# A change to a kernel

A Trainium2 kernel in raw Bass. Each change is traced through the code before it is run; then its result is given, and at the end why.

## The kernel

This version passes the check below. Lines that stand in the diff are not repeated here, as marked.

~~~python
import concourse.bass as bass
from concourse import mybir
from contextlib import ExitStack
def cond_resid_kernel(nc: bass.Bass, a, out):
    f32, f32r = mybir.dt.float32, mybir.dt.float32r
    ALU, ACT, AX = mybir.AluOpType, mybir.ActivationFunctionType, mybir.AxisListType
    B, C, L = a["x"].shape
    GROUP = a["W0"].shape[0]
    TAPS = a["W0"].shape[1] // C
    G = C // GROUP
    PH = C // GROUP
    N = L // PH
    BLK = (PH + TAPS - 1) // PH
    HALO = BLK // 2
    K = a["e0"].shape[0]
    KI = K + 1
    DMA = 16
    ODD = 2
    ctx = ExitStack()
    with ctx:
        def sb(name, shape, dt=f32):
            return ctx.enter_context(nc.sbuf_tensor(name, shape, dt))
        def sem(name):
            return ctx.enter_context(nc.semaphore(name))
        x_in = sb("x_in", [C, ODD, L])
        x_ch = sb("x_ch", [C, PH, N])
        x_ph = sb("x_ph", [C, G, N])
        x_hi = sb("x_hi", [C, G, N + 2 * HALO], f32r)
# ... lines 29 to 40 stand in the diff
        mix = [sb(f"mix{l}", [C, B, KI]) for l in range(2)]
# ... lines 42 to 58 stand in the diff
        side = sb("side", [C, 1])
        cw = [sb(f"cw{l}", [C, C]) for l in range(2)]
        w0 = [sb(f"w0_{l}", [C, C]) for l in range(2)]
        w1 = [sb(f"w1_{l}", [C, C]) for l in range(2)]
        w2 = [sb(f"w2_{l}", [C, K]) for l in range(2)]
        b0 = [sb(f"b0_{l}", [C, 1]) for l in range(2)]
        b1 = [sb(f"b1_{l}", [C, 1]) for l in range(2)]
        b2 = [sb(f"b2_{l}", [1, K]) for l in range(2)]
        bias_k = [sb(f"bias_k{l}", [K, C]) for l in range(2)]
        h1 = [sb(f"h1_{l}", [C, B]) for l in range(2)]
        h2 = [sb(f"h2_{l}", [C, B]) for l in range(2)]
        top = [sb(f"top{l}", [B, 1]) for l in range(2)]
        total = [sb(f"total{l}", [B, 1]) for l in range(2)]
        share = [sb(f"share{l}", [B, 1]) for l in range(2)]
        att = [sb(f"att{l}", [B, KI]) for l in range(2)]
# ... lines 74 to 84 stand in the diff
        ident_ready = sem("identity_ready")
        h1_done = sem("hidden1_in_psum")
        h1_ready = sem("hidden1_in_sbuf")
        h2_done = sem("hidden2_in_psum")
        h2_ready = sem("hidden2_in_sbuf")
        score_done = sem("scores_in_psum")
        top_ready = sem("score_maximum_negated")
        exp_ready = sem("exponentials_ready")
        share_ready = sem("one_over_their_sum")
        att_ready = sem("attention_ready")
        diag_ready = sem("attention_on_diagonal")
        att_t_done = sem("attention_transposed_in_psum")
        att_t_ready = sem("attention_transposed_in_sbuf")
        mix_done = sem("mix_third_in_psum")
        mix_copied = sem("mix_third_in_sbuf")
        bias_l_done = sem("layer_bias_in_psum")
        bias_l_ready = sem("layer_bias_in_sbuf")
        ctx_done = sem("context_in_psum")
        ctx_ready = sem("context_bias_in_sbuf")
        masks_ready = sem("spread_and_group_masks")
        bias4_g_ready = sem("bias4_masked_by_group")
        bias4_done = sem("bias4_in_psum")
        bias4_all = sem("bias4_in_sbuf")
        eye_ready = sem("identity_expert_written")
        band_zeroed = sem("band_zeroed")
        band_ready = sem("band_with_residual")
        w_hi_ready = sem("conv_weights_high")
# ... lines 112 to 133 stand in the diff
        x4_moved = sem("x4_moved_to_channel_rows")
        x_joined = sem("x_out_phases_joined")
        x_stored = [sem(f"x_stored{n}") for n in range(ODD)]
        SETUP_LOADS = [(cond_t, a["cond_t"]), (side, a["side"])]
        for l in range(2):
            SETUP_LOADS += [(w0[l], a[f"w0_{l}"]), (w1[l], a[f"w1_{l}"]), (w2[l], a[f"w2_{l}"]),
                            (b0[l], a[f"b0_{l}"]), (b1[l], a[f"b1_{l}"]), (b2[l], a[f"b2_{l}"]),
                            (cw[l], a[f"cw{l}"]), (bias_k[l], a[f"bias_k{l}"])]
        EXPERT_LOADS = 2
        ALL_ZEROED = 2 + 4 * 2
        THIRDS = 3
        THIRD = B * KI // THIRDS
        ALL_LOADED = DMA * (len(SETUP_LOADS) + EXPERT_LOADS)
        def wait(eng, s, value):
            if not (isinstance(value, int) and value <= 0):
                eng.wait_ge(s, value)
        block = ctx.enter_context(nc.Block())
        @block.sync
        def _(sp):
            def load(b, slot):
                sp.dma_start(x_in[:, slot, :], a["x"][b, :, :]).then_inc(x_loaded[slot], DMA)
            def move_x(b):
                for g in range(G):
                    sp.dma_start(x_ph[:, g, :], x_ch[GROUP * g:GROUP * (g + 1), :, :]
                                 ).then_inc(x_moved, DMA)
            def move_x1(b, g):
                sp.wait_ge(x1_ready, G * b + g + 1)
                sp.dma_start(x1_ch[GROUP * g:GROUP * (g + 1), :, :], x1_ph[:, g, :]
                             ).then_inc(x1_moved, DMA)
            def move_x4(b):
                wait(sp, x_joined, b)
                for g in range(G):
                    sp.wait_ge(x4_ready, G * b + g + 1)
                    sp.dma_start(x4_ch[GROUP * g:GROUP * (g + 1), :, :],
# ... lines 168 to 174 stand in the diff
                if whole or b + 3 < B:
                    load(b + 3, (slot + 3) % ODD)
                for g in range(1, G):
                    move_x1(b, g)
                if whole or b >= 1:
                    move_x4(b - 1)
                if whole or b >= 2:
                    store(b - 2, slot)
            def place_taps(l):
# ... lines 184 to 190 stand in the diff
                        sp.dma_start(band[l][rows, ms[0]:ms[-1] + 1, q, :, :],
                                     w[:, first:first + PH * (len(ms) - 1) + 1:PH, :, :]
                                     ).then_inc(taps_placed[l], DMA)
# ... lines 194 to 200 stand in the diff
            for b in range(2):
                step(b, b, whole=False)
            with sp.Fori(1, (B - 4) // 2) as i:
                for odd in range(ODD):
# ... lines 205 to 210 stand in the diff
            store(B - 1, 1)
            for slot in range(ODD):
                sp.wait_ge(x_stored[slot], DMA * B // ODD)
        @block.gpsimd
        def _(pool):
            pool.memset(ident[:, :], 0.0).then_inc(zeroed, 1)
            pool.memset(ones[:, :], 1.0).then_inc(zeroed, 1)
            for h in (x_hi, x_lo, x3_hi, x3_lo):
                for edge in (h[:, :, 0:HALO], h[:, :, N + HALO:N + 2 * HALO]):
                    pool.memset(edge.bitcast(f32), 0.0).then_inc(zeroed, 1)
            for l in range(2):
                pool.memset(band[l][:, :, :, :, :], 0.0).then_inc(band_zeroed, 1)
            pool.wait_ge(zeroed, ALL_ZEROED)
            pool.affine_select(out=ident[:, :], in_=ident[:, :], compare_op=ALU.not_equal, fill=1.0,
                               base=0, pattern=[[-1, C]], channel_multiplier=1
# ... lines 226 to 243 stand in the diff
                nc.scalar.activation(h1[l][:, :], bank[l][:, 0:B], ACT.Gelu, bias=b0[l][:, :]
                                     ).then_inc(h1_ready, 1)
            for l in range(2):
                act.wait_ge(h2_done, l + 1)
                nc.scalar.activation(h2[l][:, :], bank[2 + l][:, 0:B], ACT.Gelu, bias=b1[l][:, :]
                                     ).then_inc(h2_ready, 1)
            for l in range(2):
                act.wait_ge(top_ready, l + 1)
                nc.scalar.activation(att[l][:, 0:K], bank[4 + l][0:B, 0:K], ACT.Exp, bias=top[l][:, :],
                                     accum_out=total[l][:, :]).then_inc(exp_ready, 1)
            def join(b, slot, turn):
                act.wait_ge(x4_moved, DMA * G * (b + 1))
                wait(act, x_stored[slot], DMA * turn)
                nc.scalar.copy(x_out[:, slot, :].rearrange("c (n p) -> c p n", p=PH), x4_ch[:, :, :]
                               ).then_inc(x_joined, 1)
            def evacuate_x1(b):
# ... lines 260 to 296 stand in the diff
            dve.wait_ge(ident_ready, 1)
            nc.vector.tensor_reduce(in_rank[:, :], ident[:, :].rearrange("p (g c) -> p c g", g=G),
                                    AX.X, ALU.add).then_inc(masks_ready, 1)
# ... lines 300 to 308 stand in the diff
            for l in range(2):
                nc.vector.tensor_copy(expert[l][:, K, :], ident[:, :]).then_inc(eye_ready, 1)
                nc.vector.memset(att[l][:, K:KI], 1.0).then_inc(eye_ready, 1)
            dve.wait_ge(s_in, ALL_LOADED)
            for l, to in enumerate((bias1, bias4_ch)):
                dve.wait_ge(ctx_done, l + 1)
                nc.vector.tensor_scalar(to[:, :], bank[6 + l][:, 0:B], side[:, :], None, ALU.add
                                        ).then_inc(ctx_ready, 1)
            dve.wait_ge(ctx_ready, 2)
# ... lines 318 to 342 stand in the diff
                    whole = band[l][:, m, :, :, :].rearrange("r q g o -> r g o q")
                    hi, lo = (w[l][:, m, :, :].rearrange("r g (o q) -> r g o q", q=PH)
                              for w in (w_hi, w_lo))
                    nc.vector.tensor_copy(hi, whole).then_inc(w_hi_ready, 1)
                    dve.wait_ge(w_hi_ready, BLK * l + m + 1)
# ... lines 348 to 354 stand in the diff
                                        ).then_inc(top_ready, 1)
            for l in range(2):
                dve.wait_ge(exp_ready, l + 1)
                nc.vector.reciprocal(share[l][:, :], total[l][:, :]).then_inc(share_ready, 1)
                dve.wait_ge(share_ready, l + 1)
                nc.vector.tensor_scalar(att[l][:, 0:K], att[l][:, 0:K], share[l][:, :], None, ALU.mult
                                        ).then_inc(att_ready, 1)
                dve.wait_ge(att_ready, l + 1)
                dve.wait_ge(eye_ready, 4)
                nc.vector.tensor_tensor(att_diag[l].rearrange("p (b k) -> p b k", k=KI),
                                        att[l][:, :].unsqueeze(1).broadcast_to([B, B, KI]),
                                        ident[0:B, 0:B].unsqueeze(2).broadcast_to([B, B, KI]), ALU.mult
                                        ).then_inc(diag_ready, 1)
            for l in range(2):
                dve.wait_ge(att_t_done, l + 1)
                nc.vector.tensor_copy(att_t[l][:, :], bank[l][0:K, 0:B]).then_inc(att_t_ready, 1)
            for l in range(2):
                for n in range(THIRDS):
                    dve.wait_ge(mix_done, THIRDS * l + n + 1)
                    nc.vector.tensor_copy(
                        mix[l][:, :, :].rearrange("p b k -> p (b k)")[:, n * THIRD:(n + 1) * THIRD],
                        bank[2 + n][:, 0:THIRD]).then_inc(mix_copied, 1)
            for l in range(2):
                dve.wait_ge(bias_l_done, l + 1)
                nc.vector.tensor_copy(bias_l[l][:, :], bank[l][:, 0:B]).then_inc(bias_l_ready, 1)
            dve.wait_ge(bias4_done, 1)
            nc.vector.tensor_copy(bias4[:, :, :].rearrange("p g b -> p (g b)"), bank[7][:, 0:G * B]
                                  ).then_inc(bias4_all, 1)
            dve.wait_ge(mix_copied, 2 * THIRDS)
            dve.wait_ge(bias4_all, 1)
            dve.wait_ge(bias_l_ready, 2)
            def mix_experts(b, l):
                wait(dve, mix_ready, 2 * b + l)
                nc.vector.tensor_tensor(weighted[:, :, :], expert[l][:, :, :],
                                        mix[l][:, b, :].unsqueeze(2).broadcast_to([C, KI, C]),
                                        ALU.mult).then_inc(weighted_ready, 1)
# ... lines 391 to 438 stand in the diff
            for l in range(2):
                nc.tensor.matmul(bank[l][:, 0:B], w0[l][:, :], cond_t[:, :], start=True, stop=True
                                 ).then_inc(h1_done, 1)
            for l in range(2):
                nc.tensor.matmul(bank[6 + l][:, 0:B], cw[l][:, :], cond_t[:, :], start=True, stop=True
                                 ).then_inc(ctx_done, 1)
            for l in range(2):
                pe.wait_ge(h1_ready, l + 1)
                nc.tensor.matmul(bank[2 + l][:, 0:B], w1[l][:, :], h1[l][:, :], start=True, stop=True
                                 ).then_inc(h2_done, 1)
            pe.wait_ge(ident_ready, 1)
            for l in range(2):
                pe.wait_ge(h2_ready, l + 1)
                nc.tensor.matmul(bank[4 + l][0:B, 0:K], h2[l][:, :], w2[l][:, :], start=True, stop=False)
# ... lines 453 to 459 stand in the diff
            for l in range(2):
                pe.wait_ge(h1_ready, l + 1)
                pe.wait_ge(att_ready, l + 1)
                nc.tensor.transpose(bank[l][0:K, 0:B], att[l][:, 0:K], ident[0:B, 0:B]
                                    ).then_inc(att_t_done, 1)
            for l in range(2):
                pe.wait_ge(diag_ready, l + 1)
                for n in range(THIRDS):
                    if l == 0:
                        pe.wait_ge(exp_ready, 2)
                    else:
                        pe.wait_ge(mix_copied, n + 1)
                    nc.tensor.matmul(bank[2 + n][:, 0:THIRD], ones[0:B, :],
                                     att_diag[l][:, n * THIRD:(n + 1) * THIRD], start=True, stop=True
                                     ).then_inc(mix_done, 1)
            for l in range(2):
                pe.wait_ge(att_t_ready, l + 1)
                nc.tensor.matmul(bank[l][:, 0:B], bias_k[l][:, :], att_t[l][:, :], start=True,
                                 stop=True).then_inc(bias_l_done, 1)
# ... lines 479 to 494 stand in the diff
                    elif isinstance(b, int) and b == 1:
                        pe.wait_ge(x1_ready, g + 3)
                    elif not isinstance(b, int) or b >= 2:
                        pe.wait_ge(x4_ready, G * (b - 2) + g + 3)
# ... lines 499 to 508 stand in the diff
                        pe.wait_ge(x4_ready, G * (b - 1) + g + 3)
                    else:
                        pe.wait_ge(x1_ready, G * (b + 1) + g + 3)
# ... lines 512 to 537 stand in the diff
                conv1(b)
                if not isinstance(b, int) or b >= 1:
                    conv4(b - 1)
                middle(b)
            pe.wait_ge(w_lo_ready, BLK)
            step(0)
            pe.wait_ge(w_lo_ready, 2 * BLK)
            step(1)
            with pe.Fori(2, B) as b:
                step(b)
            conv4(B - 1, after_x4=True)
def kernel(**inputs):
    import numpy as np
    import concourse.bacc as bacc
    from concourse.bass_utils import run_bass_kernel_spmd
    def grouped(w):
        out_c, in_c, k = w.shape
        return w.reshape(out_c // in_c, in_c, in_c, k).transpose(2, 3, 0, 1).reshape(in_c, -1)
    v = {n: np.asarray(x) for n, x in inputs.items()}
    laid = {
        "x": v["x"], "cond_t": v["cond_128"].T, "side": v["fside_S_0"][:, None],
        "W0": grouped(v["L0_cond_weight"]), "W1": grouped(v["L3_cond_weight"]),
        "cw0": v["L0_cond_c_weight"].T, "cw1": v["L3_cond_c_weight"].T,
        "e0": v["L1_cond_weight"][..., 0], "e1": v["L2_cond_weight"][..., 0].transpose(0, 2, 1),
    }
    for l in range(2):
        n = f"L{l + 1}_cond_"
        laid |= {f"w0_{l}": v[n + "W0"], f"w1_{l}": v[n + "W1"], f"w2_{l}": v[n + "W2"],
                 f"b0_{l}": v[n + "b0"][:, None], f"b1_{l}": v[n + "b1"][:, None],
                 f"b2_{l}": v[n + "b2"][None, :], f"bias_k{l}": v[n + "bias_k"]}
    nc = bacc.Bacc("TRN2", target_bir_lowering=False, num_devices=1)
    arrays, args = {}, {}
    for name, x in laid.items():
        x = np.ascontiguousarray(x)
        arrays[f"in_{name}"] = x
        args[name] = nc.dram_tensor(f"in_{name}", x.shape, mybir.dt.from_np(x.dtype),
                                    kind="ExternalInput").ap()
    out = nc.dram_tensor("out", v["x"].shape, mybir.dt.from_np(v["x"].dtype),
                         kind="ExternalOutput").ap()
    cond_resid_kernel(nc, args, out)
    return run_bass_kernel_spmd(nc, [arrays], core_ids=[0]).results[0]["out"]
~~~

## The check

Each version is built for the chip and then run in the instruction-level simulator with its race detector on. The run must end, and the outputs must be finite and agree with the reference within bounds. A version can fail by a data race, a semaphore race, a deadlock, NaN or inf, wrong values, a read of memory that it has not written, or a refusal by the build. The simulator fills memory that was never written with NaN and refuses most reads of bytes that still belong to an earlier tile. The race detector takes semaphore waits and drains, with what follows from them, as order. Queue order serves between TensorE's matmuls and transposes, except in the row-tile case below; on another engine it does not order a compute instruction's write after an earlier compute instruction's read, whatever the distance. It also counts as data races, when nothing orders them, two engines on one PSUM bank and 32-partition quadrant, reads included; two matmuls from different row tiles of one tiling mode into one bank and quadrant; and two Pool instructions in which different Q7 cores both read or both write the same 16 partitions, the cores being counted from each operand's start partition. A wait on an engine's compute instruction covers its earlier compute instructions. Most reads of SBUF or PSUM bytes last written under another tensor's name are refused, padding included.

## Change 1, to the kernel above

~~~diff
--- before.py
+++ after.py
@@ -29,12 +29,17 @@
         x_lo = sb("x_lo", [C, G, N + 2 * HALO], f32r)
         x1_ph = sb("x1_ph", [C, G, N])
         x1_ch = sb("x1_ch", [C, PH, N])
+        x1_hi = sb("x1_hi", [C, PH, N], f32r)
+        x1_lo = sb("x1_lo", [C, PH, N], f32r)
+        x3_ch = sb("x3_ch", [C, PH, N])
+        x3_ph = sb("x3_ph", [C, G, N])
         x3_hi = sb("x3_hi", [C, G, N + 2 * HALO], f32r)
         x3_lo = sb("x3_lo", [C, G, N + 2 * HALO], f32r)
         x4_ph = sb("x4_ph", [C, G, N])
         x4_ch = sb("x4_ch", [C, PH, N])
         x_out = sb("x_out", [C, ODD, L])
-        band = [sb(f"band{l}", [C, BLK, PH, G, GROUP]) for l in range(2)]
+        band = [x_out[:, l, 0:BLK * PH * C].rearrange("r (m q g o) -> r m q g o", m=BLK, q=PH, g=G)
+                for l in range(2)]
         w_hi = [sb(f"w_hi{l}", [C, BLK, G, C], f32r) for l in range(2)]
         w_lo = [sb(f"w_lo{l}", [C, BLK, G, C], f32r) for l in range(2)]
         expert = [sb(f"expert{l}", [C, KI, C]) for l in range(2)]
@@ -42,17 +47,17 @@
         weighted = sb("weighted", [C, KI, C])
         mixed = [sb(f"mixed{l}", [C, C]) for l in range(2)]
         m_t = sb("m_t", [C, C])
+        m_hi = sb("m_hi", [C, C], f32r)
+        m_lo = sb("m_lo", [C, C], f32r)
         bias1 = sb("bias1", [C, B])
         bias_l = [sb(f"bias_l{l}", [C, B]) for l in range(2)]
         bias4_ch = sb("bias4_ch", [C, B])
         bias4 = sb("bias4", [C, G, B])
-        vec_g = sb("vec_g", [C, G])
-        bias3_now = sb("bias3_now", [C, G])
+        bias3_now = sb("bias3_now", [C, 1])
         bias4_now = sb("bias4_now", [C, G])
         ident = sb("ident", [C, C])
         ones = sb("ones", [C, C])
         in_rank = sb("in_rank", [C, GROUP])
-        spread_qc = sb("spread_qc", [C, PH, GROUP])
         spread_cq = sb("spread_cq", [C, GROUP, PH])
         in_group = sb("in_group", [C, G])
         cond_t = sb("cond_t", [C, B])
@@ -74,11 +79,13 @@
         att_t = [sb(f"att_t{l}", [K, B]) for l in range(2)]
         att_diag = [t.rearrange("p g n -> p (g n)")[:, 0:B * KI] for t in (x1_ch[0:B, :, :], x4_ch[0:B, :, :])]
         bias4_g = x4_ph[:, 0, 0:G * B].rearrange("p (g b) -> p g b", g=G)
-        bank = [ctx.enter_context(nc.psum_tensor(f"bank{n}", [C, N], f32)) for n in range(8)]
+        pair = [ctx.enter_context(nc.psum_tensor(f"pair{n}", [C, 2, N], f32)) for n in range(2)]
+        quad = ctx.enter_context(nc.psum_tensor("quad", [C, PH, N], f32))
+        bank = [pair[0][:, 0, :], pair[0][:, 1, :], *(quad[:, n, :] for n in range(PH)),
+                pair[1][:, 0, :], pair[1][:, 1, :]]
         conv_bank = bank[0:2]
-        mid_bank = bank[2:2 + G]
-        prep = bank[6]
-        m_ps, v_ps, b_ps = prep[:, 0:C], prep[:, C:C + 1], prep[:, C + 4:C + 4 + G]
+        mid_bank = quad
+        m_ps, v_ps = bank[6][:, 0:C], bank[6][:, C:C + 1]
         s_in = sem("setup_loaded")
         taps_placed = [sem(f"conv_taps_placed{l}") for l in range(2)]
         zeroed = sem("ident_ones_halos_filled")
@@ -112,22 +119,23 @@
         w_lo_ready = sem("conv_weights_low")
         weighted_ready = sem("experts_weighted")
         x_loaded = [sem(f"x_loaded{n}") for n in range(ODD)]
-        x_cut = sem("x_cut_in_phases")
+        x_cut = sem("x_half_cut_in_phases")
         x_moved = sem("x_moved_to_phase_rows")
-        x_split = sem("x_split")
+        x_hi_ready = sem("x_high_ready")
+        x_lo_ready = sem("x_low_ready")
         conv1_done = sem("conv1_group_done")
         x1_ready = sem("x1_group_evacuated")
         x1_moved = sem("x1_moved_to_channel_rows")
         mix_ready = sem("mixed_matrices_ready")
         m_done = sem("middle_matrix_in_psum")
-        m_ready = sem("middle_matrix_in_sbuf")
+        m_ready = sem("middle_matrix_split")
         v_done = sem("middle_vector_in_psum")
-        v_ready = sem("middle_vector_masked")
-        b_done = sem("middle_bias_in_psum")
-        b_ready = sem("middle_bias_in_sbuf")
-        mid_done = sem("middle_group_done")
-        x3_hi_ready = sem("x3_high_ready")
-        x3_lo_ready = sem("x3_low_ready")
+        bias3_ready = sem("x3_bias_ready")
+        x1_split = sem("x1_phase_split")
+        mid_done = sem("middle_phase_done")
+        x3_ready = sem("x3_half_evacuated")
+        x3_moved = sem("x3_moved_to_phase_rows")
+        x3_split = sem("x3_group_split")
         bias4_ready = sem("bias4_ready")
         conv4_done = sem("conv4_group_done")
         x4_ready = sem("x4_group_evacuated")
@@ -168,7 +176,14 @@
                                  x4_ph[:, g, :]).then_inc(x4_moved, DMA)
             def store(b, slot):
                 sp.dma_start(out[b, :, :], x_out[:, slot, :]).then_inc(x_stored[slot], DMA)
+            def move_x3(b):
+                sp.wait_ge(x3_ready, 2 * b + 2)
+                for g in range(G):
+                    sp.dma_start(x3_ph[:, g, :], x3_ch[GROUP * g:GROUP * (g + 1), :, :]
+                                 ).then_inc(x3_moved, DMA)
             def step(b, slot, whole=True):
+                if whole or b >= 1:
+                    move_x3(b - 1)
                 move_x1(b, 0)
                 if whole or b + 1 < B:
                     move_x(b + 1)
@@ -184,7 +199,7 @@
                 sp.wait_ge(band_zeroed, l + 1)
                 w = a[f"W{l}"].rearrange("c (k g o) -> c k g o", k=TAPS, g=G)
                 for p in range(PH):
-                    rows = (slice(p, PH * (GROUP - 1) + p + 1, PH), slice(GROUP * p, GROUP * (p + 1)))[l]
+                    rows = slice(p, PH * (GROUP - 1) + p + 1, PH)
                     for q in range(PH):
                         ms = [m for m in range(BLK) if 0 <= PH * m + p - q < TAPS]
                         first = PH * ms[0] + p - q
@@ -194,7 +209,7 @@
             load(0, 0)
             load(1, 1)
             place_taps(0)
-            sp.wait_ge(x_cut, 1)
+            sp.wait_ge(x_cut, 2)
             move_x(0)
             load(2, 0)
             place_taps(1)
@@ -205,6 +220,7 @@
                     step(2 * i + odd, odd)
             for b in range(B - 4, B):
                 step(b, b % ODD, whole=False)
+            move_x3(B - 1)
             move_x4(B - 1)
             store(B - 2, 0)
             sp.wait_ge(x_joined, B)
@@ -226,18 +242,21 @@
                                ).then_inc(ident_ready, 1)
         @block.scalar
         def _(act):
-            def cut(b, slot, turn):
-                act.wait_ge(x_loaded[slot], DMA * (turn + 1))
-                wait(act, x_moved, DMA * G * b)
-                nc.scalar.copy(x_ch[:, :, :], x_in[:, slot, :].rearrange("c (n p) -> c p n", p=PH)
+            def cut(b, slot, turn, half):
+                if half == 0:
+                    act.wait_ge(x_loaded[slot], DMA * (turn + 1))
+                    wait(act, x_moved, DMA * G * b)
+                phases = slice(half * PH // 2, (half + 1) * PH // 2)
+                nc.scalar.copy(x_ch[:, phases, :],
+                               x_in[:, slot, :].rearrange("c (n p) -> c p n", p=PH)[:, phases, :]
                                ).then_inc(x_cut, 1)
             for to, of in SETUP_LOADS:
                 act.dma_start(to[:, :], of).then_inc(s_in, DMA)
             for l in range(2):
                 act.dma_start(expert[l][:, 0:K, :], a[f"e{l}"].rearrange("k r c -> r k c")
                               ).then_inc(s_in, DMA)
-            cut(0, 0, 0)
-            cut(1, 1, 0)
+            for half in range(2):
+                cut(0, 0, 0, half)
             act.wait_ge(s_in, ALL_LOADED)
             for l in range(2):
                 act.wait_ge(h1_done, l + 1)
@@ -260,37 +279,58 @@
                 wait(act, x1_moved, DMA * G * b)
                 for g in range(G):
                     act.wait_ge(conv1_done, G * b + g + 1)
-                    nc.scalar.copy(x1_ph[:, g, :], conv_bank[g % 2][:, :]).then_inc(x1_ready, 1)
-            def evacuate_x4(b):
-                act.wait_ge(bias4_ready, b + 1)
-                wait(act, x4_moved, DMA * G * b)
-                for g in range(G):
-                    act.wait_ge(conv4_done, G * b + g + 1)
-                    nc.scalar.activation(x4_ph[:, g, :], conv_bank[g % 2][:, :], ACT.Identity,
-                                         bias=bias4_now[:, g:g + 1]).then_inc(x4_ready, 1)
-            def round_x3(b):
-                act.wait_ge(b_ready, b + 1)
-                for g in range(G):
-                    act.wait_ge(mid_done, G * b + g + 1)
-                    nc.scalar.activation(x3_hi[:, g, HALO:N + HALO], mid_bank[g][:, :], ACT.Identity,
-                                         bias=bias3_now[:, g:g + 1]).then_inc(x3_hi_ready, 1)
+                    nc.scalar.copy(x1_ph[:, g, :], conv_bank[g % 2]).then_inc(x1_ready, 1)
+            def evacuate_x4(b, g):
+                if g == 0:
+                    act.wait_ge(bias4_ready, b + 1)
+                    wait(act, x4_moved, DMA * G * b)
+                act.wait_ge(conv4_done, G * b + g + 1)
+                nc.scalar.activation(x4_ph[:, g, :], conv_bank[g % 2], ACT.Identity,
+                                     bias=bias4_now[:, g:g + 1]).then_inc(x4_ready, 1)
+            def evacuate_x3(b):
+                act.wait_ge(bias3_ready, b + 1)
+                wait(act, x3_moved, DMA * G * b)
+                for half in range(2):
+                    act.wait_ge(mid_done, PH * b + PH // 2 * (half + 1))
+                    phases = slice(half * PH // 2, (half + 1) * PH // 2)
+                    nc.scalar.activation(x3_ch[:, phases, :], mid_bank[:, phases, :], ACT.Identity,
+                                         bias=bias3_now[:, :]).then_inc(x3_ready, 1)
+            def round_x(b):
+                act.wait_ge(x_moved, DMA * G * (b + 1))
+                wait(act, conv1_done, G * b)
+                nc.scalar.copy(x_hi[:, :, HALO:N + HALO], x_ph[:, :, :]).then_inc(x_hi_ready, 1)
             def step(b, slot, turn, first=False, last=False):
                 evacuate_x1(b)
+                if not (last and slot == 1):
+                    round_x(b + 1)
+                if not first:
+                    evacuate_x4(b - 1, 0)
+                    evacuate_x4(b - 1, 1)
                 if not last:
-                    cut(b + 2, slot, turn + 1)
+                    cut(b + 2, slot, turn + 1, 0)
                 if not first:
-                    evacuate_x4(b - 1)
-                round_x3(b)
+                    evacuate_x4(b - 1, 2)
+                if not last:
+                    cut(b + 2, slot, turn + 1, 1)
+                if not first:
+                    evacuate_x4(b - 1, 3)
+                evacuate_x3(b)
                 if not first:
                     join(b - 1, 1 - slot, turn - 1 + slot)
+            round_x(0)
+            for half in range(2):
+                cut(1, 1, 0, half)
             for b in range(2 * ODD):
                 step(b, b % ODD, b // ODD, first=(b == 0))
+                if b == 0:
+                    act.wait_ge(w_lo_ready, 2 * BLK)
             with act.Fori(2, B // ODD - 1) as i:
                 for odd in range(ODD):
                     step(ODD * i + odd, odd, i)
             for b in range(B - ODD, B):
                 step(b, b % ODD, b // ODD, last=True)
-            evacuate_x4(B - 1)
+            for g in range(G):
+                evacuate_x4(B - 1, g)
             join(B - 1, (B - 1) % ODD, (B - 1) // ODD)
         @block.vector
         def _(dve):
@@ -300,9 +340,6 @@
             nc.vector.tensor_reduce(in_group[:, :], ident[:, :].rearrange("p (g c) -> p g c", g=G),
                                     AX.X, ALU.add).then_inc(masks_ready, 1)
             dve.wait_ge(masks_ready, 2)
-            nc.vector.tensor_copy(spread_qc[:, :, :],
-                                  in_rank[:, :].unsqueeze(1).broadcast_to([C, PH, GROUP])
-                                  ).then_inc(masks_ready, 1)
             nc.vector.tensor_copy(spread_cq[:, :, :],
                                   in_rank[:, :].unsqueeze(2).broadcast_to([C, GROUP, PH])
                                   ).then_inc(masks_ready, 1)
@@ -318,25 +355,17 @@
             nc.vector.tensor_tensor(bias4_g, bias4_ch[:, :].unsqueeze(1).broadcast_to([C, G, B]),
                                     in_group[:, :].unsqueeze(2).broadcast_to([C, G, B]), ALU.mult
                                     ).then_inc(bias4_g_ready, 1)
-            def split_x(b):
-                dve.wait_ge(x_moved, DMA * G * (b + 1))
-                wait(dve, conv1_done, G * b)
-                nc.vector.tensor_copy(x_hi[:, :, HALO:N + HALO], x_ph[:, :, :]).then_inc(x_split, 1)
-                dve.wait_ge(x_split, 2 * b + 1)
+            def low_x(b):
+                dve.wait_ge(x_hi_ready, b + 1)
                 nc.vector.tensor_tensor(x_lo[:, :, HALO:N + HALO], x_ph[:, :, :],
                                         x_hi[:, :, HALO:N + HALO].bitcast(f32), ALU.subtract
-                                        ).then_inc(x_split, 1)
+                                        ).then_inc(x_lo_ready, 1)
             def conv_weights(l):
                 dve.wait_ge(taps_placed[l], DMA * PH * PH)
-                middle = band[l][:, HALO, :, :, :]
-                if l == 0:
-                    middle = middle.rearrange("r q g o -> r g o q")
-                    same = ident[:, :].rearrange("r (o q) -> r o q", q=PH)
-                else:
-                    middle = middle.rearrange("r q g o -> r g q o")
-                    same = ident[:, :].rearrange("r (q o) -> r q o", q=PH)
+                middle = band[l][:, HALO, :, :, :].rearrange("r q g o -> r g o q")
+                same = ident[:, :].rearrange("r (o q) -> r o q", q=PH)
                 nc.vector.tensor_tensor(middle, middle,
-                                        same.unsqueeze(1).broadcast_to([C, G, *same.shape[1:]]),
+                                        same.unsqueeze(1).broadcast_to([C, G, GROUP, PH]),
                                         ALU.add).then_inc(band_ready, 1)
                 dve.wait_ge(band_ready, l + 1)
                 for m in range(BLK):
@@ -348,7 +377,7 @@
                     nc.vector.tensor_tensor(lo, whole, hi.bitcast(f32), ALU.subtract
                                             ).then_inc(w_lo_ready, 1)
             conv_weights(0)
-            split_x(0)
+            low_x(0)
             for l in range(2):
                 dve.wait_ge(score_done, l + 1)
                 nc.vector.tensor_reduce(top[l][:, :], bank[4 + l][0:B, 0:K], AX.X, ALU.max, negate=True
@@ -391,48 +420,60 @@
                 dve.wait_ge(weighted_ready, 2 * b + l + 1)
                 nc.vector.tensor_reduce(mixed[l][:, :], weighted[:, :, :].rearrange("p k c -> p c k"),
                                         AX.X, ALU.add).then_inc(mix_ready, 1)
-            def copy_m(b):
+            def split_m(b):
                 dve.wait_ge(m_done, b + 1)
                 nc.vector.tensor_copy(m_t[:, :], m_ps).then_inc(m_ready, 1)
-            def mask_vector(b):
+                dve.wait_ge(m_ready, 3 * b + 1)
+                nc.vector.tensor_copy(m_hi[:, :], m_t[:, :]).then_inc(m_ready, 1)
+                dve.wait_ge(m_ready, 3 * b + 2)
+                nc.vector.tensor_tensor(m_lo[:, :], m_t[:, :], m_hi[:, :].bitcast(f32), ALU.subtract
+                                        ).then_inc(m_ready, 1)
+            def set_bias3(b):
+                wait(dve, x3_ready, 2 * b)
                 dve.wait_ge(v_done, b + 1)
-                nc.vector.scalar_tensor_tensor(vec_g[:, :], v_ps.broadcast_to([C, G]),
-                                               bias_l[1][:, bass.ds(b, 1)], in_group[:, :],
-                                               op0=ALU.add, op1=ALU.mult).then_inc(v_ready, 1)
-            def copy_bias3(b):
-                dve.wait_ge(b_done, b + 1)
-                nc.vector.tensor_copy(bias3_now[:, :], b_ps).then_inc(b_ready, 1)
+                nc.vector.tensor_scalar(bias3_now[:, :], v_ps, bias_l[1][:, bass.ds(b, 1)], None,
+                                        ALU.add).then_inc(bias3_ready, 1)
+            def split_x1(b):
+                dve.wait_ge(x1_moved, DMA * G * (b + 1))
+                for q in range(PH):
+                    nc.vector.tensor_copy(x1_hi[:, q, :], x1_ch[:, q, :]).then_inc(x1_split, 1)
+                    dve.wait_ge(x1_split, 2 * (PH * b + q) + 1)
+                    nc.vector.tensor_tensor(x1_lo[:, q, :], x1_ch[:, q, :],
+                                            x1_hi[:, q, :].bitcast(f32), ALU.subtract
+                                            ).then_inc(x1_split, 1)
+            def split_x3(b):
+                for g in range(G):
+                    dve.wait_ge(x3_moved, DMA * (G * b + g + 1))
+                    hi, lo = (x[:, g, HALO:N + HALO] for x in (x3_hi, x3_lo))
+                    nc.vector.tensor_copy(hi, x3_ph[:, g, :]).then_inc(x3_split, 1)
+                    dve.wait_ge(x3_split, 2 * (G * b + g) + 1)
+                    nc.vector.tensor_tensor(lo, x3_ph[:, g, :], hi.bitcast(f32), ALU.subtract
+                                            ).then_inc(x3_split, 1)
             def set_bias4(b):
                 wait(dve, x4_ready, G * b)
                 nc.vector.tensor_scalar(bias4_now[:, :], bias4[:, :, b], 0.0, None, ALU.add
                                         ).then_inc(bias4_ready, 1)
-            def low_x3(b):
-                for g in range(G):
-                    dve.wait_ge(x3_hi_ready, G * b + g + 1)
-                    nc.vector.scalar_tensor_tensor(x3_lo[:, g, HALO:N + HALO], mid_bank[g][:, :],
-                                                   bias3_now[:, g:g + 1],
-                                                   x3_hi[:, g, HALO:N + HALO].bitcast(f32),
-                                                   op0=ALU.add, op1=ALU.subtract
-                                                   ).then_inc(x3_lo_ready, 1)
-            def step(b, last=False):
-                copy_m(b)
+            def step(b, first=False, last=False):
+                split_m(b)
                 if not last:
                     mix_experts(b + 1, 0)
-                mask_vector(b)
+                if not first:
+                    split_x3(b - 1)
+                set_bias3(b)
                 if not last:
                     mix_experts(b + 1, 1)
-                copy_bias3(b)
+                split_x1(b)
                 if not last:
-                    split_x(b + 1)
+                    low_x(b + 1)
                 set_bias4(b)
-                low_x3(b)
             for l in range(2):
                 mix_experts(0, l)
             conv_weights(1)
-            step(0)
+            step(0, first=True)
             with dve.Fori(1, B - 1) as b:
                 step(b)
             step(B - 1, last=True)
+            split_x3(B - 1)
         @block.tensor
         def _(pe):
             pe.wait_ge(s_in, ALL_LOADED)
@@ -453,7 +494,7 @@
                 nc.tensor.matmul(bank[4 + l][0:B, 0:K], ones[0:1, 0:B], b2[l][:, :], start=False,
                                  stop=True).then_inc(score_done, 1)
             pe.wait_ge(bias4_g_ready, 1)
-            pe.wait_ge(masks_ready, 4)
+            pe.wait_ge(masks_ready, 3)
             nc.tensor.matmul(bank[7][:, 0:G * B], spread_cq[:, :, :].rearrange("p c q -> p (c q)"),
                              bias4_g.rearrange("p g b -> p (g b)"), start=True, stop=True
                              ).then_inc(bias4_done, 1)
@@ -479,16 +520,14 @@
             pe.wait_ge(mix_copied, 2 * THIRDS)
             pe.wait_ge(bias_l_ready, 2)
             def conv(l, g, hi, lo, done):
-                parts = ((w_hi, hi), (w_hi, lo), (w_lo, hi))
-                last = len(parts) * BLK - 1
-                for n in range(last + 1):
-                    w, x = parts[n // BLK]
-                    m = n % BLK
-                    mm = nc.tensor.matmul(conv_bank[g % 2][:, :], w[l][:, m, g, :], x[:, g, m:m + N],
-                                          start=(n == 0), stop=(n == last))
+                for m in range(BLK):
+                    for w, x in ((w_hi, hi), (w_hi, lo), (w_lo, hi)):
+                        mm = nc.tensor.matmul(conv_bank[g % 2], w[l][:, m, g, :], x[:, g, m:m + N],
+                                              start=(m == 0 and x is hi and w is w_hi),
+                                              stop=(m == BLK - 1 and w is w_lo))
                 mm.then_inc(done, 1)
             def conv1(b):
-                pe.wait_ge(x_split, 2 * b + 2)
+                pe.wait_ge(x_lo_ready, b + 1)
                 for g in range(G):
                     if g >= 2:
                         pe.wait_ge(x1_ready, G * b + g - 1)
@@ -499,10 +538,9 @@
                     conv(0, g, x_hi, x_lo, conv1_done)
                     if g == 1:
                         middle_vector(b)
-                middle_bias(b)
             def conv4(b, after_x4=False):
                 for g in range(G):
-                    pe.wait_ge(x3_lo_ready, G * b + g + 1)
+                    pe.wait_ge(x3_split, 2 * (G * b + g + 1))
                     if g >= 2:
                         pe.wait_ge(x4_ready, G * b + g - 1)
                     elif after_x4:
@@ -512,26 +550,21 @@
                     conv(1, g, x3_hi, x3_lo, conv4_done)
             def middle_matrix(b):
                 pe.wait_ge(mix_ready, 2 * b + 2)
-                wait(pe, b_ready, b)
+                wait(pe, bias3_ready, b)
                 nc.tensor.matmul(m_ps, mixed[0][:, :], mixed[1][:, :], start=True, stop=True
                                  ).then_inc(m_done, 1)
             def middle_vector(b):
-                pe.wait_ge(m_ready, b + 1)
+                pe.wait_ge(m_ready, 3 * b + 3)
                 nc.tensor.matmul(v_ps, m_t[:, :], bias1[:, bass.ds(b, 1)], start=True, stop=False)
-                nc.tensor.matmul(v_ps, mixed[1][:, :], bias_l[0][:, bass.ds(b, 1)], start=False, stop=True
-                                 ).then_inc(v_done, 1)
-            def middle_bias(b):
-                pe.wait_ge(v_ready, b + 1)
-                nc.tensor.matmul(b_ps, spread_qc[:, :, :].rearrange("p q c -> p (q c)"), vec_g[:, :],
-                                 start=True, stop=True).then_inc(b_done, 1)
+                nc.tensor.matmul(v_ps, mixed[1][:, :], bias_l[0][:, bass.ds(b, 1)], start=False,
+                                 stop=True).then_inc(v_done, 1)
             def middle(b):
-                pe.wait_ge(x1_moved, DMA * G * (b + 1))
-                for g in range(G):
-                    wait(pe, x3_lo_ready, G * (b - 1) + g + 1)
-                    for q in range(PH):
-                        mm = nc.tensor.matmul(mid_bank[g][GROUP * q:GROUP * (q + 1), :],
-                                              m_t[:, GROUP * g:GROUP * (g + 1)], x1_ch[:, q, :],
-                                              start=True, stop=True)
+                wait(pe, x3_ready, 2 * b)
+                for q in range(PH):
+                    pe.wait_ge(x1_split, 2 * (PH * b + q + 1))
+                    for m, x in ((m_hi, x1_hi), (m_hi, x1_lo), (m_lo, x1_hi)):
+                        mm = nc.tensor.matmul(mid_bank[:, q, :], m[:, :], x[:, q, :],
+                                              start=(m is m_hi and x is x1_hi), stop=(m is m_lo))
                     mm.then_inc(mid_done, 1)
             def step(b):
                 middle_matrix(b)
~~~

### Trace

1. The diff, hunk by hunk.
   - Buffers: adds x1_hi, x1_lo, x3_ch, x3_ph, m_hi, m_lo. `band` becomes a view of x_out. vec_g and spread_qc go, and bias3_now shrinks to [C, 1].
   - PSUM: eight bank tensors become pair[0], quad and pair[1]. mid_bank = quad, and b_ps goes.
   - Semaphores: x_split becomes x_hi_ready and x_lo_ready. v_ready, b_done, b_ready and the x3_hi/x3_lo ones go. bias3_ready, x1_split, x3_ready, x3_moved and x3_split come in.
   - SP: move_x3 is added, the tap rows are strided for both layers, and x_cut is awaited at 2.
   - ACT: cut works in halves, round_x writes x_hi, evacuate_x3 is new, and a wait on w_lo_ready follows step 0.
   - DVE: low_x, split_m, set_bias3, split_x1 and split_x3. masks_ready loses one increment.
   - PE: masks_ready is awaited at 3, taps run inside parts in a new order, and middle goes phase by phase with three split products.

2. Counts. masks_ready gets two reduces and one spread_cq copy, 3 in all, and PE waits for 3. split_m increments m_ready three times, and middle_vector waits for 3b+3. mid_done gets PH per b, and evacuate_x3 waits for 4b+2 and 4b+4 with PH = 4. These agree.

3. Does band inside x_out collide with join? join(0) is the first writer of x_out on ACT and sits in step(1). `act.wait_ge(w_lo_ready, 2 * BLK)` stands after step(0), and the 2*BLK-th low weight follows every read of both bands on DVE. The bytes carry one tensor name, x_out. With a nine-tap kernel the view needs 3*4*128 = 1536 of 2048 elements; the shapes are not printed. No clash.

4. PSUM. evacuate_x3 half 0 reads quad phases 0 and 1 while PE writes phases 2 and 3. With N = 512 each phase is its own 2 KiB bank. middle(b) begins with `wait(pe, x3_ready, 2 * b)`, so the former reads are over. Bank 6: v_ps is written after m_ready 3b+3, and the next m_ps after bias3_ready b+1. Both orders hold. The Trainium skill allows one ScalarE read over several PSUM banks.

5. Reuse of x_ch and x_in. Does move_x(b+1) on SP see cut(b+1) finished? It follows move_x1(b, 0), which waits for `x1_ready >= G*b + 1`. On ACT, evacuate_x1(b) comes after both halves of cut(b+1): for b = 0 they stand before step(0), and for b = 1 they stand in step(0). A wait on an engine's compute instruction covers its earlier compute instructions. The refill of x_in by load(b+3) follows the same wait.

6. x_hi and x_lo in steady state. round_x(b) waits for x_moved at DMA*G*(b+1) and conv1_done at G*b. low_x(b) waits for x_hi_ready b+1, and conv1(b) waits for x_lo_ready b+1. A middle trip, b = 5: round_x(5) runs in ACT step 4 after evacuate_x1(4). SP step 4 issues move_x(5) after x1_ready 17, which ACT has already given. The chain moves forward.

7. The first trip of that chain needs its place in each queue, since x_hi used to be written by DVE itself and is now written by ACT. DVE at set-up reads, in order: `conv_weights(0)`, `low_x(0)`, then `for l in range(2): dve.wait_ge(score_done, l + 1)` with the maximum that increments top_ready. low_x(0) starts with `dve.wait_ge(x_hi_ready, b + 1)`, that is x_hi_ready >= 1. Who raises it first?

8. Only round_x increments x_hi_ready. Its first call is `round_x(0)`, after the definition of ACT's step. ACT's order before it is: setup DMAs, cut(0) halves 0 and 1, the wait for ALL_LOADED, Gelu h1 twice, Gelu h2 twice, then `act.wait_ge(top_ready, l + 1)` with the Exp for l = 0 and 1, then the definitions, then round_x(0).

9. The cycle by values. ACT stands at top_ready >= 1. top_ready is 0 until DVE runs the first negated maximum, which is queued behind low_x(0). DVE stands at x_hi_ready >= 1. x_hi_ready is 0 until ACT passes both Exp waits. Neither can move on any schedule, because each engine runs its own program in order. Could another increment free one of them? The printed lines hold one increment of top_ready (`).then_inc(top_ready, 1)` on DVE) and one of x_hi_ready (in round_x). Lines 348 to 354 of the listing are shown in the diff and end in that same reduce. In the old version split_x(0) waited, of other engines' work, only for x_moved 64, fed by SP after cut(0), so no wait crossed there.

10. Do the engines reach that point without an earlier fault? DVE's conv_weights(0) needs taps_placed[0] at DMA*16, and SP places those taps before its x_cut wait. SP passes `x_cut >= 2` from the two halves of cut(0), then move_x(0), load(2, 0) and place_taps(1) go out. PE computes hidden layers and scores, then waits for att_ready. Everything before the block is ordered as before.

11. Remaining place: split_x3 waits for `x3_moved >= DMA*(G*b + g + 1)`, while move_x3 issues four DMAs on that one semaphore with no wait between them. Per the Trainium skill, DMA completion is not FIFO, and increments from a later DMA can fill an earlier count. So the wait for 16 at b = 0, g = 0 can be met by increments of g = 1. That is a semaphore race, but it lies in DVE step 1, behind the stalled low_x(0), and is never reached.

12. Weighing. The set-up cycle between ACT and DVE is certain and comes before the main loop. The x3_moved race would come only afterwards. No build rule appears broken: the new operands are SBUF or PSUM views of fp32 or f32r on engines that may access them. The forecast is a hang in set-up, with ACT waiting for top_ready and DVE for x_hi_ready.

Verdict before the run: it deadlocks (chance of passing: 2 in 100).

### Result

The version deadlocked.

~~~text
DeadlockException: Deadlock detected!
simulate(): machine quiescent with 17 timeline(s) still parked — deadlock:
  core 0 I-1136: parked on SemWait { wait: SyncWait { sync_type: semaphore, id: 113, ant_name: Some("attention_ready"), wait_mode: sem_ge_imm, wait_value: Some(1), wait_reg: None }, receive_overhead_ns: 29 }
  core 0 I-1563: parked on SemWait { wait: SyncWait { sync_type: semaphore, id: 96, ant_name: Some("barrier_Pool_Activation_PE_DVE_SP_gather"), wait_mode: sem_ge_imm, wait_value: Some(4), wait_reg: None }, receive_overhead_ns: 8 }
  core 0 I-439: parked on SemWait { wait: SyncWait { sync_type: semaphore, id: 110, ant_name: Some("score_maximum_negated"), wait_mode: sem_ge_imm, wait_value: Some(1), wait_reg: None }, receive_overhead_ns: 8 }
  core 0 I-813: parked on SemWait { wait: SyncWait { sync_type: semaphore, id: 137, ant_name: Some("x_high_ready"), wait_mode: sem_ge_imm, wait_value: Some(1), wait_reg: None }, receive_overhead_ns: 7 }
[cut]
~~~

## Trying a fix

Steps 7 to 9 found this: I-439 is ACT parked on `score_maximum_negated` >= 1, I-813 is DVE parked on `x_high_ready` >= 1. `low_x(0)` must follow the score maxima. Step 11's hidden `x3_moved` race needs one wait for all G moves. The message is cut.

~~~diff
--- before.py
+++ after.py
@@ -378,5 +378,4 @@
                                             ).then_inc(w_lo_ready, 1)
             conv_weights(0)
-            low_x(0)
             for l in range(2):
                 dve.wait_ge(score_done, l + 1)
@@ -443,6 +442,6 @@
                                             ).then_inc(x1_split, 1)
             def split_x3(b):
+                dve.wait_ge(x3_moved, DMA * G * (b + 1))
                 for g in range(G):
-                    dve.wait_ge(x3_moved, DMA * (G * b + g + 1))
                     hi, lo = (x[:, g, HALO:N + HALO] for x in (x3_hi, x3_lo))
                     nc.vector.tensor_copy(hi, x3_ph[:, g, :]).then_inc(x3_split, 1)
@@ -469,4 +468,5 @@
             for l in range(2):
                 mix_experts(0, l)
+            low_x(0)
             conv_weights(1)
             step(0, first=True)
~~~

DVE now raises `top_ready` twice before it needs `x_hi_ready`, so ACT passes both exponentials and reaches `round_x(0)`; PE needs `x_lo_ready` only in its first `conv1`. The single `x3_moved` wait counts all four DMAs, and the next four follow `middle(b)`, hence this wait. No count or buffer changes. The risk is a further fault in the main loop, which has not yet run; its chains recount cleanly. Chance of passing: 87 in 100.

The patched version passed the check.

The pass confirms that moving `low_x(0)` clears the cycle; not run on a chip. The `x3_moved` hunk was not tested alone. Both cure; the latter gives up splitting a group before all four have moved. "must follow" is false: an earlier `round_x(0)` would do. "needs one wait for all G moves" is false: a semaphore for each group would do, since the next move of that group is ordered after its wait. "only in its first" is false: every `conv1(b)` waits. "No count" is false: `x3_moved` waits for `DMA * G * (b + 1)`. "follow `middle(b)`": they follow `middle(b + 1)`.

## Why change 1 failed

Each engine's program runs in order by the code, and neither increment has another source. The Trainium skill (Debugging Trainium Hangs) lists an unsatisfiable set of semaphore waits as a cause of hangs, so a chip would hang too.

Before the change, `split_x(0)` stood in the same place, but of other engines' work it waited only for x_moved at 64, which SP supplied after the cut, and the vector engine wrote x_hi itself.

The trace in hindsight. Steps 7 to 9 decided it, and they hold. Step 1 has one slip that does not bear on the verdict: in the new `conv` the three parts run inside each tap, not the taps inside the parts.

Step 11 named a second fault, one x3_moved count over four unordered DMAs. The first run stopped before it, and the patched version replaced that wait, so no run shows the race itself. By the code it is real: the increments of g = 1 are ordered neither after the wait for g = 0 nor after the increments which that wait counts.

Step 3's nine taps and step 4's N = 512 rest on shapes not printed. The failing run did not reach the reuse of band and PSUM in the main loop; the patched version ran through it and passed the check.

To carry over. When a write moves from one engine's queue to another and gains a semaphore, list the first trip of both queues in set-up, and check that nothing ahead of the new increment waits for something queued behind the new wait.
